# A change to a kernel

A Trainium2 kernel in raw Bass for eight cores. Each change is traced through the code before it is run; then its result is given, and at the end why.

## The inputs

From the reference program:

~~~python
kernel_name = 'mk_decoder_postln_d2_seqx_r8_21abf2'
~~~

The reference program's inputs, by name, type and shape, before any split over the cores:

~~~text
x: float32 [2, 512, 128]
ctx_768: float32 [2, 77, 96]
mask_1x1xSxS2_bk0: bool [1, 1, 512, 77]
L0_attn_ln_g: float32 [128]
L0_attn_ln_b: float32 [128]
L0_attn_Wq: float32 [128, 128]
L0_attn_bq: float32 [128]
L0_attn_Wk: float32 [128, 128]
L0_attn_bk: float32 [128]
L0_attn_Wv: float32 [128, 128]
L0_attn_bv: float32 [128]
L0_attn_Wo: float32 [128, 128]
L0_attn_bo: float32 [128]
L0_xattn_ln_gamma: float32 [128]
L0_xattn_ln_beta: float32 [128]
L0_xattn_Wq: float32 [128, 1024]
L0_xattn_Wkv: float32 [96, 2048]
L0_xattn_Wo: float32 [1024, 128]
L0_xattn_bo: float32 [128]
L0_ffn_shared_w1: float32 [512, 128]
L0_ffn_shared_b1: float32 [512]
L0_ffn_shared_w2: float32 [128, 512]
L0_ffn_shared_b2: float32 [128]
L0_ffn_router_w: float32 [8, 128]
L0_ffn_router_b: float32 [8]
L0_ffn_spec_w1: float32 [8, 512, 128]
L0_ffn_spec_b1: float32 [8, 512]
L0_ffn_spec_w2: float32 [8, 128, 512]
L0_ffn_spec_b2: float32 [8, 128]
L1_attn_ln_w: float32 [128]
L1_attn_ln_b: float32 [128]
L1_attn_Wq: float32 [128, 128]
L1_attn_Wk: float32 [128, 128]
L1_attn_Wv: float32 [128, 256]
L1_attn_Wb: float32 [128, 4]
L1_attn_o_norm_w: float32 [64]
L1_attn_Wo: float32 [256, 128]
L1_xattn_Wq: float32 [128, 128]
L1_xattn_bq: float32 [128]
L1_xattn_Wk: float32 [96, 128]
L1_xattn_bk: float32 [128]
L1_xattn_Wv: float32 [96, 128]
L1_xattn_bv: float32 [128]
L1_xattn_Wo: float32 [128, 128]
L1_xattn_bo: float32 [128]
L1_xattn_ln_gamma: float32 [128]
L1_xattn_ln_beta: float32 [128]
L1_ffn_gate_w: float32 [8, 128]
L1_ffn_expert_gate: float32 [8, 352, 128]
L1_ffn_expert_up: float32 [8, 352, 128]
L1_ffn_expert_down: float32 [8, 128, 352]
L1_ffn_shared_gate: float32 [352, 128]
L1_ffn_shared_up: float32 [352, 128]
L1_ffn_shared_down: float32 [128, 352]
~~~

## The kernel

This version passes the check below. Parts that the changes do not touch are left out, as marked.

~~~python
import numpy as np
import concourse.bass as bass
from concourse import mybir
from contextlib import ExitStack
FP = mybir.dt.float32
U32 = mybir.dt.uint32
I32 = mybir.dt.int32
U8 = mybir.dt.uint8
F16 = mybir.dt.float16
BF16 = mybir.dt.bfloat16
ALU = mybir.AluOpType
ACT = mybir.ActivationFunctionType
AX = mybir.AxisListType
CORES = 8
P = 128
B, S, D = 2, 512, 128
HT = S // P
OT = HT - 1
CTX, CD = 77, 96
# ... lines 20 to 25 left out
E = 8
# ... lines 27 to 32 left out
GH, GK, GV = 4, 32, 64
# ... lines 34 to 37 left out
NM = HT * GH
EH = 16
EP = EH * CTX
EK = (EP + P - 1) // P
KQ = HT + 1
# ... lines 43 to 47 left out
MAGIC = float(0x5F3759DF)
# ... lines 49 to 65 left out
def program(nc, a):
    ctx = ExitStack()
    with ctx:
        def sb(name, shape, dt=FP):
            return ctx.enter_context(nc.sbuf_tensor(name, shape, dt))
        def sem(name):
            return ctx.enter_context(nc.semaphore(name))
        ps = ctx.enter_context(nc.psum_tensor("ps", [P, 8, 512], FP))
        ident = sb("ident", [P, P])
        tabs = sb("tabs", [P, TTOT])
        cols = sb("cols", [P, len(COLS)])
        valid = sb("valid", [P, HT])
        rows = sb("rows", [P, RTOT])
        spread = sb("spread", [CTX, EK * P])
        ctxT = sb("ctxT", [CD, CTX])
        mask_u8 = sb("mask_u8", [P, HT, CTX], U8)
        mask_b = sb("mask_b", [P, HT, CTX], BF16)
        ident_b = sb("ident_b", [P, P], BF16)
        wa = sb("wa", [P, 4, 128])
        wx = sb("wx", [P, 4 * XI])
        wxq, wxkv = wx[:, 0:XI], wx[0:CD, XI:3 * XI]
        wxo = wx[:, 3 * XI:4 * XI].rearrange("p (c d) -> p c d", c=8)
        cwf = sb("cwf", [P, NE * 2 * F0])
        cw = cwf[:, :].bitcast(F16).rearrange("p (s e f) -> p s e f", s=2, e=NE)
        fb1 = sb("fb1", [P, NE, C0])
        fb2 = sb("fb2", [E, 128])
        router = sb("router", [P, 2, E])
        wd = sb("wd", [P, 516])
        wdo = sb("wdo", [P, 2, 128])
        we = sb("we", [P, 2, 128])
        wekv = sb("wekv", [CD, 256])
# ... lines 97 to 101 left out
            return cols[:, COLS.index(n):COLS.index(n) + 1]
        z = sb("z", [P, HT, D])
        xT = sb("xT", [P, S])
        res = sb("res", [P, HT, D])
        pre = sb("pre", [P, HT, D])
        bn6 = sb("bn6", [P, B * HT, 6])
        bn2 = sb("bn2", [P, B * HT, 2])
        rt = sb("rt", [P, 3, 64])
        hid = sb("hid", [P, 2, C0, 512])
        sm = sb("sm", [P, 512])
        idx = sb("idx", [P, HT, 8], U32)
        comb = sb("comb", [P, HT, E])
        wscale = sb("wscale", [P, 1])
        unused = sb("unused", [P, 1])
        warm = sb("warm", [P, 512], F16)
        combT = sb("combT", [E, S])
        class Carve:
            def __init__(self, room, at, size):
                self.at, self.room, self.size = at, room, size
            def __call__(self, *dims):
                n = int(np.prod(dims))
                v = self.room[:, self.at:self.at + n]
                self.at += n
                assert self.at <= self.size, self.at
                names = " ".join(f"d{i}" for i in range(len(dims)))
                if len(dims) > 1:
                    v = v.rearrange(f"p ({names}) -> p {names}", **{f"d{i}": d for i, d in enumerate(dims) if i})
                return v
# ... lines 130 to 132 left out
        arena = sb("arena", [P, ARENA])
# ... lines 134 to 136 left out
        a_end = cut.at
# ... lines 138 to 140 left out
        assert cut.at >= a_end
# ... lines 142 to 146 left out
        b_end = cut.at
# ... lines 148 to 151 left out
        d_raw = cut(KQ, GH * GK)
        d_v = cut(HT, GH, GV)
        d_kq = cut(KQ, GH, GK)
        d_kb = cut(HT, GH, GK)
        d_r = cut(HT, GH, GV + GK)
        d_u = cut(HT, GH, GV)
        d_sq = d_u.rearrange("p t h w -> p (t h w)")[:, 0:KQ * GH * GK].rearrange("p (t n) -> p t n", t=KQ)
        d_w = cut(HT, GH * GK)
        d_S = cut(NC, GV)
        d_P = cut(GH, CH)
        d_o = d_r.rearrange("p t h w -> p (t h w)")[:, 0:GH * GV]
        d_osq = d_r.rearrange("p t h w -> p (t h w)")[:, GH * GV:2 * GH * GV]
        d_end = cut.at
# ... lines 165 to 170 left out
        d_m, d_X = cut(CT, HT * GK), cut(NM, CH)
# ... lines 172 to 174 left out
        assert cut.at <= INV_T[1]
        inv_a, inv_x = wx[:, 2048:2048 + HB * CH], wx[:, 3072:3072 + HB * CH]
        inv_back = inv_a.rearrange("p (j a m) -> p a m j", a=2, m=NM)
# ... lines 178 to 180 left out
        assert HT * GH * 96 <= KQ * GH * GK + HT * GH * GV
        d_g = flat[:, 0:HT * GH * 96].rearrange("p (t n) -> p t n", t=HT)
        d_L = flat[:, 2048:2048 + NM * CH].rearrange("p (m j) -> p m j", j=CH)
        d_oT = wx[:, 3 * S + P:3 * S + 3 * P].rearrange("p (w n) -> p w n", w=2)
        e_kv = sb("e_kv", [CTX, 272])
        e_k1 = sb("e_k1", [P, CTX])
        e_sq = sb("e_sq", [CTX, 128])
        VG = [(k, min(k + 3, EK)) for k in range(0, EK, 3)]
# ... lines 189 to 195 left out
        def s(name):
            if name not in sems:
                sems[name] = sem(name)
            return sems[name]
# ... lines 200 to 220 left out
        LATER_NAMES = [name for name, _, _ in LATER]
# ... lines 222 to 241 left out
        def per_head(u, at):
            o = at + UH * (u % 6)
            return sm[:, o:o + UH]
# ... lines 245 to 247 left out
                eng.wait_ge(s("c_split"), e + 1)
            else:
                eng.wait_ge(s("c_split_pool"), e - BY_DVE + 1)
        Y_BANK = [7] * (HT - 2) + [0, 1]
        def score_ps(u):
            return ps[:, 2 * (u % 2):2 * (u % 2) + 2, 0:UC * CTX].rearrange("p b (j k) -> p b j k", k=CTX)
        B_MAX, B_SUM, B_RS = 0, 208, 448
        RTILES = (HT, 1)
        def r_l(which):
            return sm[:, 64:64 + RTILES[which] * E].rearrange("p (t e) -> p t e", e=E)
        def r_e(which):
# ... lines 259 to 264 stand in the diff
        block = ctx.enter_context(nc.Block())
        @block.sync
        def _(sp):
            for name, dst, src in LOADS:
                sp.dma_start(dst, src).then_inc(s("in_" + name), 16)
            for e in range(NE):
                if e >= CSTAGES:
                    c_done(sp, e - CSTAGES)
                sp.dma_start(c_stage[e % CSTAGES], a["cw"][:, e, :]).then_inc(s("in_cw%d" % (e % CSTAGES)), 16)
                if e == NE - 1:
                    for name, dst, src in LATER:
                        sp.dma_start(dst, src).then_inc(s("in_later"), 16)
            for e in range(NE):
                if e < 2:
                    c_done(sp, 4 + e)
                else:
                    sp.wait_ge(s("f_split"), e - 1)
                sp.dma_start(f_stage[:, e % 2, :], a["fw"][:, e, :]).then_inc(s("in_fw%d" % (e % 2)), 16)
            sp.wait_ge(s("out_ready"), 1)
            sp.dma_start(a["out"], res[:, OT, :]).then_inc(s("stored"), 16)
            sp.wait_ge(s("stored"), 16)
# ... lines 286 to 293 stand in the diff
                                        ALU.mult).then_inc(s("b_prob"), 1)
            def c_scale(e):
                pool.wait_ge(s("c_whigh"), e + 1)
                stage = c_stage[e % CSTAGES]
                nc.gpsimd.tensor_tensor(stage, stage, wscale[:, 0:1].to_broadcast([P, 2 * F0]), ALU.mult).then_inc(
                    s("c_scaled"), 1)
            def c_low_part(e):
                pool.wait_ge(s("c_scaled"), e - BY_DVE + 1)
                nc.gpsimd.tensor_tensor(cw[:, 1, e, :], c_stage[e % CSTAGES], cw[:, 0, e, :],
                                        ALU.subtract).then_inc(s("c_split_pool"), 1)
            for e in range(BY_DVE, CSTAGES):
                c_scale(e)
                c_low_part(e)
            for u in range(UNITS):
                weigh(u)
# ... lines 309 to 320 stand in the diff
            nc.gpsimd.tensor_tensor(d_r[:, :, :, 0:GV], d_v, b4.to_broadcast([P, HT, GH, GV]), ALU.mult)
            nc.gpsimd.tensor_tensor(d_r[:, :, :, GV:96], d_kq[:, 0:HT, :, :],
                                    b4.to_broadcast([P, HT, GH, GK]), ALU.mult).then_inc(s("d_r"), 1)
            pool.wait_ge(s("d_inv"), 1)
            pool.wait_ge(s("d_pt"), 1)
            nc.gpsimd.tensor_tensor(d_P, d_P, tab("low_incl").unsqueeze(1).to_broadcast([P, GH, CH]),
                                    ALU.mult).then_inc(s("d_causal"), 1)
            need(pool, "wdo", "cols")
# ... lines 329 to 348 stand in the diff
                act.wait_ge(s("turned"), use + 1)
                kw = {}
                if g:
                    kw["scale"] = col(g)
                if b:
                    kw["bias"] = col(b)
                nc.scalar.activation(xT[:, 0:w] if dst is None else dst, ps[:, TURN_BANK[use], 0:w], ACT.Identity,
                                     **kw).then_inc(s("xT_ready"), 1)
            def high_c(e):
                act.wait_ge(s("in_cw%d" % (e % CSTAGES)), 16 * (e // CSTAGES + 1))
                nc.scalar.activation(cw[:, 0, e, :], c_stage[e % CSTAGES], ACT.Copy, scale=WS).then_inc(
                    s("c_whigh"), 1)
            def high_f(e):
                act.wait_ge(s("in_fw%d" % (e % 2)), 16 * (e // 2 + 1))
                nc.scalar.activation(fw[:, 0, e, :], f_stage[:, e % 2, :], ACT.Copy, scale=WS).then_inc(
# ... lines 364 to 366 left out
            act.wait_ge(s("w_scale"), 1)
# ... lines 368 to 377 left out
            for g in range(2):
                act.wait_ge(s("b_kv_ps"), g + 1)
                for k in range(2):
                    q = slice(XD * k, XD * k + XD)
                    ins = nc.scalar.activation(
                        b_kT[q, 4 * g:4 * g + 4, k, :],
                        ps[q, 6 + g, 0:4 * CTX].rearrange("p (c n) -> p c n", c=4), ACT.Copy)
# ... lines 385 to 387 left out
            for g in range(2, 4):
                act.wait_ge(s("b_kv_ps"), g + 1)
                nc.scalar.activation(b_v[0:CTX, 512 * (g - 2):512 * (g - 2) + 512], ps[0:CTX, 4 + g, :],
                                     ACT.Copy).then_inc(s("b_kv"), 1)
            need(act, "wxo")
            nc.scalar.activation(b_wo[:, 0], wxo, ACT.Copy, scale=WS).then_inc(s("b_whigh"), 1)
# ... lines 394 to 402 left out
            for i in range(NI):
                if i == 0:
                    for r in range(0, QUERIES, 2):
                        act.wait_ge(s("b_ring"), r + 1)
                        nc.scalar.activation(b_q[:, r, :], ps[:, 4 + r % 4, :], ACT.Copy,
                                             scale=XD ** -0.5).then_inc(s("b_even"), 1)
                u = i - LAG
                if 0 <= u < UNITS:
                    h = UH * (u % 2)
                    act.wait_ge(s("b_ring"), QUERIES + 2 * u + 1)
                    nc.scalar.activation(b_pT[0:CTX, h:h + UC, :], ps[0:CTX, 4, :].rearrange("p (j n) -> p j n", j=UC),
                                         ACT.Copy).then_inc(s("b_even"), 1)
                if 1 <= i <= UNITS:
                    b_exp(i - 1)
                for u in b_heads(i):
                    c = UC * (u % 2)
                    act.wait_ge(s("b_pv"), u + 1)
                    nc.scalar.activation(b_oT[:, u // 2 % 2, 0, c:c + UC],
                                         ps[:, 6 + u % 2, :].rearrange("p (c n) -> p c n", n=128),
                                         ACT.Copy, scale=HS).then_inc(s("b_high"), 1)
                if 2 <= i < 2 + NE - CSTAGES:
                    high_c(CSTAGES + i - 2)
            def split_x(which, w, dst):
                use = (F, H)[which]
                act.wait_ge(s("turned"), use + 1)
                nc.scalar.activation(dst[:, 0, :], ps[:, TURN_BANK[use], 0:w], ACT.Copy, scale=XS).then_inc(
# ... lines 429 to 436 left out
            for g in range(NE):
                if g >= 2:
                    act.wait_ge(s("c_y"), g - 1)
                for c in range(C0 + 1):
# ... lines 441 to 446 left out
                    if c >= 1:
                        act.wait_ge(s("c_h"), C0 * g + c)
                        nc.scalar.activation(hp[:, g % 2, 0, c - 1, :], hid[:, g % 2, c - 1, :], ACT.Copy,
                                             scale=HS).then_inc(s("c_high"), 1)
                if g == 0:
                    act.wait_ge(s("r_gap"), 1)
                    r_gap = sm[:, 300:300 + HT]
                    nc.scalar.activation(r_gap, r_gap, ACT.Tanh, scale=0.5).then_inc(s("r_tanh"), 1)
                if g == 1:
                    act.wait_ge(s("c_combT_ps"), 1)
                    nc.scalar.activation(combT[:, :], ps[0:E, 6, :], ACT.Copy, scale=WS * HS).then_inc(
# ... lines 458 to 464 left out
            nc.scalar.activation(e_kv[:, 0:256], ps[0:CTX, 7, 0:256], ACT.Copy).then_inc(s("e_kv"), 1)
# ... lines 466 to 474 left out
            nc.scalar.activation(beta, ps[:, 6, 0:NM], ACT.Tanh, scale=0.5).then_inc(s("d_tanh"), 1)
            act.wait_ge(s("d_v_ps"), 1)
            nc.scalar.activation(d_v.rearrange("p (a t) h w -> p a (t h w)", a=2), ps[:, 0:2, :], ACT.Silu).then_inc(
                s("d_vsilu"), 1)
            for w, bank in ((0, 4), (2, 6)):
                act.wait_ge(s("d_turn_ps"), 1 + w // 2)
                n = slice(0, S) if w == 0 else slice(P * OT, S)
                nc.scalar.activation(d_T[:, w, n], ps[:, bank, 0:n.stop - n.start], ACT.Copy).then_inc(
                    s("d_turn"), 1)
            act.wait_ge(s("d_ab"), 1)
            nc.scalar.activation(d_P, ps[:, 0:GH, P * OT + 2 * CH:P * OT + 3 * CH], ACT.Copy).then_inc(s("d_pt"), 1)
            need(act, "tabs")
# ... lines 487 to 499 stand in the diff
            act.wait_ge(s("d_halves"), 1)
            nc.scalar.activation(d_X[:, :, HB:CH], inv_back[:, 1], ACT.Copy, scale=half_of[:, 1:2]).then_inc(
                s("d_half"), 1)
            for t in range(2):
                act.wait_ge(s("d_first_ps"), t + 1)
                nc.scalar.activation(d_vb[:, t, :], ps[:, t, 0:GH * 96], ACT.Copy).then_inc(s("d_first_act"), 1)
            for t in range(2):
                act.wait_ge(s("d_taken_ps"), t + 1)
                nc.scalar.activation(d_g[:, t, :], ps[:, 4 + t, 0:GH * 96], ACT.Copy).then_inc(s("d_taken_act"), 1)
            for e in (6, 7):
# ... lines 510 to 512 left out
            nc.scalar.activation(d_w[:, 0:2, :].rearrange("p t (h k) -> p t h k", h=GH), uw[:, :, :, GV:96], ACT.Copy)
            nc.scalar.activation(d_u[:, 0:2], uw[:, :, :, 0:GV], ACT.Copy).then_inc(s("d_uw"), 1)
            act.wait_ge(s("d_wT_ps"), 1)
            nc.scalar.activation(d_wT, ps[:, 4, 0:P], ACT.Copy).then_inc(s("d_wT"), 1)
            act.wait_ge(s("d_mt"), 1)
            nc.scalar.activation(d_m[:, 0:2, :], ps[:, 0:2, 0:HT * GK], ACT.Copy, scale=-1.0).then_inc(s("d_m"), 1)
            high_f(8)
            act.wait_ge(s("d_o_ps"), 1)
            for w in range(2):
                if w == 1:
                    act.wait_ge(s("d_on"), 1)
                nc.scalar.activation(d_osq.rearrange("p (h w) -> p h w", h=GH)[:, 2 * w:2 * w + 2],
                                     ps[:, 2 * w:2 * w + 2, GV:2 * GV], ACT.Square).then_inc(s("d_osq"), 1)
            act.wait_ge(s("d_oT_ps"), 1)
            nc.scalar.activation(d_oT, ps[:, 5, 0:2 * P].rearrange("p (w n) -> p w n", w=2), ACT.Copy).then_inc(
# ... lines 528 to 531 left out
            nc.scalar.activation(z[:, 0, :], ps[:, 1, 0:P], ACT.Square, accum_out=rt[:, 0, 48:49]).then_inc(s("e_qsq"), 1)
            act.wait_ge(s("e_q_ps"), 1)
            nc.scalar.activation(e_q, ps[:, 2, 0:P], ACT.Copy).then_inc(s("e_q"), 1)
# ... lines 535 to 541 left out
            nc.scalar.activation(e_oT, ps[:, 7, 0:P], ACT.Copy).then_inc(s("e_oT"), 1)
            split_x(1, P, f_xs)
            def f_high(g):
# ... lines 545 to 547 left out
                nc.scalar.activation(f_hp[:, g % FS, 0], f_hid[:, g % FS], ACT.Copy).then_inc(s("f_high"), 1)
# ... lines 549 to 561 left out
        def _(dve):
            done = [0]
            def link(ins, between=None):
                done[0] += 1
                ins.then_inc(s("dve_chain"), 1)
                at = done[0]
                if between:
                    between()
                dve.wait_ge(s("dve_chain"), at)
            def inv_sqrt(v, y, w, between=None):
                link(nc.vector.tensor_scalar(y.bitcast(I32), v.bitcast(I32), -0.5, MAGIC, ALU.mult, ALU.add))
                link(nc.vector.tensor_tensor(w, y, y, ALU.mult))
                link(nc.vector.scalar_tensor_tensor(w, w, 0.375 ** 0.5, v, ALU.mult, ALU.mult))
                link(nc.vector.scalar_tensor_tensor(w, w, -1.25 / 0.375 ** 0.5, w, ALU.add, ALU.mult))
                link(nc.vector.scalar_tensor_tensor(y, w, 1.875, y, ALU.add, ALU.mult))
                if between:
                    between()
# ... lines 579 to 584 stand in the diff
                nc.vector.tensor_scalar(part, v, guard, 0.375 ** 0.5, op, ALU.mult)
                link(nc.vector.tensor_scalar(V, v, guard, None, op))
                link(nc.vector.tensor_scalar(y.bitcast(I32), V.bitcast(I32), -0.5, MAGIC, ALU.mult, ALU.add))
                link(nc.vector.tensor_scalar(w, y, y, part, ALU.mult, ALU.mult))
                link(nc.vector.scalar_tensor_tensor(w, w, -1.25 / 0.375 ** 0.5, w, ALU.add, ALU.mult))
                link(nc.vector.scalar_tensor_tensor(y, w, 1.875, y, ALU.add, ALU.mult))
                link(nc.vector.tensor_scalar(w, y, y, half, ALU.mult, ALU.mult))
                link(nc.vector.scalar_tensor_tensor(y, w, 1.5, y, ALU.add, ALU.mult))
                return y
            def stats(src, t0, t1, at=0):
                for t in range(t0, t1):
                    ins = nc.vector.bn_stats(bn6[:, at + t, :], src[:, t, :])
                return ins
            def means(t0, t1):
                for t in range(t0, t1):
                    ins = nc.vector.bn_aggr(bn2[:, t, :], bn6[:, t, :])
                link(ins)
            def apply(src, dst, y, t0=0, t1=HT, at=0, tell=False):
                for t in range(t0, t1):
                    ins = nc.vector.tensor_scalar(dst[:, t, :], src[:, t, :], bn2[:, at + t, 0:1], y[:, t - t0:t - t0 + 1],
                                                  ALU.subtract, ALU.mult)
                    if tell:
                        ins.then_inc(s("z_ready"), 1)
                return ins
            EPS = 1e-5
            def norm(src, dst, t0=0, t1=HT, known=0, tell=False):
                link(stats(src, t0 + known, t1))
                means(t0, t1)
                v, w, y = (rt[:, k, 0:t1 - t0] for k in range(3))
                link(nc.vector.tensor_scalar(v, bn2[:, t0:t1, 1], EPS, None, ALU.add))
                inv_sqrt(v, y, w)
                return apply(src, dst, y, t0, t1, tell=tell)
# ... lines 617 to 631 stand in the diff
                return row(n).unsqueeze(1).to_broadcast([P, k, ROFF[n][1]])
            def shift(bank):
                L, Ex, m = r_l(1), r_e(1), sm[:, 300:301]
                dve.wait_ge(s("r_logit"), 2)
                link(nc.vector.tensor_copy(L, ps[:, bank, 0:E].rearrange("p (t e) -> p t e", e=E)))
                link(nc.vector.tensor_reduce(m, L, AX.X, ALU.max))
                nc.vector.tensor_tensor(Ex, L, m.unsqueeze(2).to_broadcast([P, 1, E]),
                                        ALU.subtract).then_inc(s("r_shift"), 1)
            def r_top(n):
                return sm[:, 320:320 + n * E].rearrange("p (t e) -> p t e", e=E)
            def likeliest(n, L):
# ... lines 643 to 646 left out
            def which_ones(n, L, between=None):
                top, at = r_top(n), sm[:, 352:352 + n * E].rearrange("p (t e) -> p t e", e=E)
                for t in range(n):
                    ins = nc.vector.max_index(idx[:, t, :], top[:, t, :], L[:, t, :])
                link(ins, between)
                link(nc.vector.tensor_copy(at, idx[:, 0:n, :]))
                return at
            def place(which, at):
                n = RTILES[which]
                top = r_top(n)
                iota = tab("iota").unsqueeze(1).to_broadcast([P, n, E])
                hit = [sm[:, o:o + n * E].rearrange("p (t e) -> p t e", e=E) for o in (384, 416)]
                for k in range(2):
                    ins = nc.vector.tensor_tensor(hit[k], iota, at[:, :, k:k + 1].to_broadcast([P, n, E]), ALU.is_equal)
                link(ins)
                for k in range(2):
                    ins = nc.vector.tensor_tensor(hit[k], hit[k], top[:, :, k:k + 1].to_broadcast([P, n, E]), ALU.mult)
# ... lines 664 to 666 left out
            r_gap = sm[:, 300:300 + HT]
# ... lines 668 to 674 left out
            def route_by_gap():
                at = which_ones(HT, r_l(0))
# ... lines 677 to 680 left out
                place(0, at)
            def route(eps, beside):
                L, Ex = r_l(1), r_e(1)
                den, total, inv, two, weight = (sm[:, o:o + n] for o, n in ((448, E), (300, 1), (308, 1), (312, 1),
# ... lines 685 to 687 left out
                at = which_ones(1, L, beside[0])
# ... lines 689 to 694 left out
                link(nc.vector.tensor_tensor(L, Ex, inv.unsqueeze(2).to_broadcast([P, 1, E]), ALU.mult), beside[2])
                likeliest(1, L)
                top = r_top(1)
                link(nc.vector.tensor_tensor(two, top[:, :, 0], top[:, :, 1], ALU.add))
                link(nc.vector.tensor_scalar(two, two, eps, WS * HS, ALU.add, ALU.mult))
                link(nc.vector.reciprocal(weight, two), beside[3])
                link(nc.vector.tensor_tensor(top[:, :, 0:2], top[:, :, 0:2],
                                             weight.unsqueeze(2).to_broadcast([P, 1, 2]), ALU.mult))
                place(1, at)
            nc.vector.memset(warm[:, :], 0.0).then_inc(s("warm"), 1)
            need(dve, "x")
            stats(res, 0, HT)
# ... lines 707 to 715 stand in the diff
            nc.vector.tensor_tensor(a_zo, z[:, :, :], a_zo, ALU.subtract).then_inc(s("z_ready"), HT)
            need(dve, "rows")
            nc.vector.scalar_tensor_tensor(pre[:, :, :], res[:, :, :], 2.0, rowb("a_bo", HT), ALU.mult, ALU.add)
            dve.wait_ge(s("a_q"), 1)
            dve.wait_ge(s("a_kd_ps"), 1)
            nc.vector.tensor_tensor(a_prod, a_q, ps[:, 1, :], ALU.mult).then_inc(s("a_prod"), 1)
            dve.wait_ge(s("a_th"), 1)
            link(nc.vector.tensor_scalar(a_th, a_th, 0.5, -0.5, ALU.mult, ALU.add))
            dve.wait_ge(s("a_vd_ps"), 1)
            dve.wait_ge(s("a_v_ps"), 1)
            link(nc.vector.tensor_tensor(a_th, a_th, ps[:, 2, :], ALU.mult))
# ... lines 727 to 791 left out
            for t in (OT - 1, OT):
                b_add(t)
            dve.wait_ge(s("b_yadd"), HT)
            norm(pre, res, known=OT - 1, tell=True)
# ... lines 796 to 830 left out
                    link(nc.vector.tensor_tensor(pre[:, :, :], ps[:, 6, :].rearrange("p (t d) -> p t d", t=HT),
                                                 pre[:, :, :], ALU.add))
                if g in F_BESIDE_C:
                    split_f(F_BESIDE_C.index(g))
            norm_twice(pre, res, z)
            nc.vector.tensor_tensor(pre[:, OT, :], res[:, OT, :], res[:, OT, :], ALU.add)
            o, kv = ROFF["e_bk"][0], rt[0:CTX, 0, 48:49]
            nc.vector.memset(e_kv[:, 256:272], 1.0)
            dve.wait_ge(s("e_kv"), 1)
            link(nc.vector.tensor_tensor(e_kv[:, 0:256], e_kv[:, 0:256], rows[0:CTX, o:o + 256], ALU.add))
            link(nc.vector.scalar_tensor_tensor(e_sq[:, :], e_kv[:, 0:128], 1.0, e_kv[:, 0:128], ALU.mult, ALU.mult,
# ... lines 842 to 848 stand in the diff
                need(dve, "valid")
                link(nc.vector.tensor_scalar(beta, beta, 0.5, 0.5, ALU.mult, ALU.add))
                nc.vector.tensor_tensor(b3, b3, valid[:, :].unsqueeze(2).to_broadcast([P, HT, GH]), ALU.mult)
# ... lines 852 to 859 stand in the diff
            nc.vector.tensor_tensor(d_kb, d_kq[:, 0:HT, :, :], b3.unsqueeze(3).to_broadcast([P, HT, GH, GK]),
                                    ALU.mult).then_inc(s("d_norm"), 1)
            dve.wait_ge(s("d_turn_ps"), 3)
            nc.vector.tensor_copy(d_T[:, 1, :], ps[:, 5, :]).then_inc(s("d_turn"), 1)
            low = tab("low16")[:, CH - 1:CH]
            nc.vector.tensor_scalar(half_of[:, 0:1], low, -1.0, None, ALU.mult)
            nc.vector.tensor_scalar(half_of[:, 1:2], low, 1.0, None, ALU.add).then_inc(s("d_halves"), 1)
            dve.wait_ge(s("d_gram"), 1)
            grams = bass.AP(tensor=ps[:, :, :].tensor, offset=0,
                            ap=[[8 * 512, P], [1, HB], [CH, 2], [P, NM]])
            nc.vector.transpose(inv_a, grams).then_inc(s("d_ab"), 1)
# ... lines 871 to 875 left out
            def at(room, off, *dims):
                buf, base = rooms[room]
                row_len = int(np.prod(buf.shape[1:]))
                whole = buf[tuple(slice(None) for _ in buf.shape)]
                return bass.AP(tensor=whole.tensor, offset=base + off, ap=[[row_len, P]] + [list(d) for d in dims])
            for sz in (2, 4, 8):
# ... lines 882 to 884 left out
                for second in range(2):
                    todo, off = [], 0
                    for p0 in range(0, sz, w):
                        if second:
# ... lines 889 to 891 left out
                            out = at("x", sz * CH + CH * p0, (step, g), (CH, ni), (1, nk))
                        else:
# ... lines 894 to 896 left out
                            out = at("t", p0, (sz * sz, g), (sz, ni), (1, nk))
                        prod = "p", off, nk * nj, nj, 1, ni * nk * nj
                        def piece(v, n):
                            room, o, si, sk, sj, sg = v
                            if g > ni:
                                return at(room, o + si * n, (sg, g), (sk, nk), (sj, nj))
                            return at(room, o + sg * n, (si, ni), (sk, nk), (sj, nj))
# ... lines 904 to 906 left out
                        todo.append((out, at("p", off, (nj, g * ni * nk), (1, nj))))
# ... lines 908 to 912 left out
            nc.vector.transpose(inv_a, at("x", 0, (CH, HB), (0, 2), (1, HB))).then_inc(s("d_inv"), 1)
# ... lines 914 to 929 left out
            nc.vector.tensor_copy(d_w[:, 2:HT, :].rearrange("p t (h k) -> p t h k", h=GH), uw[:, :, :, GV:96])
            nc.vector.tensor_copy(d_u[:, 2:HT], uw[:, :, :, 0:GV]).then_inc(s("d_uw"), 1)
            dve.wait_ge(s("d_mt"), 1)
            nc.vector.tensor_scalar(d_m[:, 2:CT, :], ps[:, 2:CT, 0:HT * GK], -1.0, None, ALU.mult).then_inc(s("d_m"), 1)
            for n in range(NC - 1):
                step = ps[:, SB[n % len(SB)], GV * (n // len(SB)):GV * (n // len(SB)) + GV]
                dve.wait_ge(s("d_step"), n + 1)
                if n == 0:
                    ins = nc.vector.tensor_copy(d_S[:, 1, :], step)
                else:
                    ins = nc.vector.tensor_tensor(d_S[:, n + 1, :], step, d_S[:, n, :], ALU.add)
                ins.then_inc(s("d_state"), 1)
# ... lines 942 to 948 stand in the diff
                    dve.wait_ge(s("d_osq"), 1)
                nc.vector.tensor_copy(d_o.rearrange("p (h w) -> p h w", h=GH)[:, 2 * w:2 * w + 2],
# ... lines 951 to 958 stand in the diff
                                                    yy[:, h:h + 1], pre[:, OT, :], ALU.mult, ALU.add))
# ... lines 960 to 966 stand in the diff
            split_f(8)
            dve.wait_ge(s("e_pv"), 1)
            den = rt[:, 0, 16:32]
            link(nc.vector.reciprocal(den, ps[:, 6, 128:144]))
            nc.vector.tensor_tensor(e_o.rearrange("p (h d) -> p h d", h=EH),
                                    ps[:, 6, 0:128].rearrange("p (h d) -> p h d", h=EH),
                                    den.unsqueeze(2).to_broadcast([P, EH, D // EH]), ALU.mult).then_inc(s("e_o"), 1)
            dve.wait_ge(s("e_y"), 1)
            y = ps[:, 2, 256:384]
# ... lines 976 to 982 stand in the diff
            link(nc.vector.tensor_copy(pre[:, OT, :], res[:, OT, :]))
            low_x(1, P, f_xs)
            shift(1)
            def f_acc(g):
                dve.wait_ge(s("f_y"), g + 1)
                gather(g, 6 + g % 2, (OT,), 1.0 / (WS * HS)).then_inc(s("f_acc"), 1)
                dve.wait_ge(s("f_acc"), g + 1)
            def f_h(g):
                dve.wait_ge(s("f_silu"), g + 1)
                dve.wait_ge(s("f_up_ps"), g + 1)
                h = f_hid[:, g % FS].rearrange("p c n -> p (c n)")
# ... lines 994 to 1009 left out
        def _(pe):
# ... lines 1011 to 1016 left out
            def keep_warm(n, bank, w=512, at=0, start=True):
                for _ in range(n):
                    mm(ps[:, bank, at:at + w], warm[:, 0:128], warm[:, 0:w], start=start, stop=True,
# ... lines 1020 to 1066 left out
            def b_scores(u):
# ... lines 1068 to 1075 left out
                for b in range(2):
                    bank = 2 * (u % 2) + b
                    mm(ps[:, bank, 0:UC * CTX], ident_b[:, :],
                       mask_b[:, t, :].unsqueeze(1).to_broadcast([P, UC, CTX]), start=True, stop=False,
# ... lines 1080 to 1106 left out
            def b_project(t):
                if t == 0:
                    pe.wait_ge(s("b_wo"), 1)
                for k in range(8):
                    if t < OT and k == 0 or t == OT and k == UC:
# ... lines 1112 to 1135 left out
            for t in (OT - 1, OT):
# ... lines 1137 to 1201 left out
            mm(ps[:, 5, 0:128], xT[:, P * OT:S], wd[:, 0:128], start=True, stop=True).then_inc(s("d_q_ps"), 1)
# ... lines 1203 to 1224 left out
            for h in range(GH):
                q = slice(GK * h, GK * h + GK)
                for t in range(HT):
                    for c in range(CT):
                        n, o = 128 * t + CH * c, 128 * t
                        ins = mm(ps[CH * c:CH * c + CH, h, o:o + CH], d_T[q, 0, n:n + CH], d_T[q, 1, n:n + CH],
                                 start=True, stop=True, tile_position=(GK * h, CH * c))
                        ins = mm(ps[CH * c:CH * c + HB, h, o + CH:o + CH + HB], d_T[q, 0, n + HB:n + CH],
                                 d_T[q, 1, n + HB:n + CH], start=True, stop=True, tile_position=(GK * h, CH * c))
                        if t == OT:
                            ins = mm(ps[CH * c:CH * c + CH, h, o + 2 * CH:o + 3 * CH], d_T[q, 0, n:n + CH],
                                     d_T[q, 2, n:n + CH], start=True, stop=True, tile_position=(GK * h, CH * c))
            ins.then_inc(s("d_gram"), 1)
# ... lines 1238 to 1251 stand in the diff
            pe.wait_ge(s("d_half"), 2)
            def in_chunks(out, left, right, start, stop):
                for h in range(GH):
                    for c in range(CT):
                        q = slice(CH * c, CH * c + CH)
                        ins = mm(out[q, 96 * h:96 * h + 96], left(h)[q, :], right[q, 96 * h:96 * h + 96],
                                 start=start(h), stop=stop, tile_position=(CH * c, CH * c), skip_group_check=True)
                return ins
            for t in range(HT):
                in_chunks(ps[:, t, :], lambda h: d_X[:, HT * h + t, :], d_r[:, t].rearrange("p h w -> p (h w)"),
# ... lines 1262 to 1268 stand in the diff
                          lambda h: True, True).then_inc(s("d_taken_ps"), 1)
            for t in range(HT):
                pe.wait_ge(s("d_taken_act" if t < 2 else "d_taken_dve"), t % 2 + 1)
                in_chunks(ps[:, t, :], lambda h: d_X[:, HT * h + t, :], d_g[:, t, :],
                          lambda h: False, True).then_inc(s("d_uw_ps"), 1)
            keep_warm(W[17], 7)
            pe.wait_ge(s("d_uw"), 2)
            nc.tensor.transpose(ps[:, 4, 0:128], d_w[:, OT, :], ident[:, :]).then_inc(s("d_wT_ps"), 1)
            for c in range(CT):
                q = slice(CH * c, CH * c + CH)
                for t in range(HT):
                    for h in range(GH):
                        ins = mm(ps[GK * h:GK * h + GK, c, GK * t:GK * t + GK], d_w[q, t, GK * h:GK * h + GK],
                                 d_kq[q, t, h, :], start=True, stop=True, tile_position=(CH * c, GK * h))
            ins.then_inc(s("d_mt"), 1)
            def d_new(n):
                t, c = divmod(n, CT)
                q, o = slice(CH * c, CH * c + CH), GV * (n // len(SB))
                for h in range(GH):
                    ins = mm(ps[GK * h:GK * h + GK, SB[n % len(SB)], o:o + GV], d_kq[q, t, h, :], d_u[q, t, h, :],
                             start=(n < len(SB)), stop=(n == 0), tile_position=(CH * c, GK * h),
                             skip_group_check=True)
                return ins
            def d_against_state(n):
                c = n - CT * OT
                for w, side in enumerate((d_wT[:, CH * c:CH * c + CH], d_T[:, 2, CH * n:CH * n + CH])):
                    for h in range(GH):
                        k = slice(GK * h, GK * h + GK)
                        ins = mm(ps[CH * c:CH * c + CH, h, GV * w:GV * w + GV], side[k, :], d_S[k, n, :],
                                 start=(w == 0), stop=(w == 0), tile_position=(GK * h, CH * c),
# ... lines 1299 to 1307 left out
            for n in range(1, NC - 1):
                t, c = divmod(n, CT)
                o = GV * (n // len(SB))
                pe.wait_ge(s("d_state"), n)
                for h in range(GH):
                    k = slice(GK * h, GK * h + GK)
                    ins = mm(ps[k, SB[n % len(SB)], o:o + GV], d_m[k, c, GK * t:GK * t + GK], d_S[k, n, :],
                             start=False, stop=True, tile_position=(GK * h, GK * h), skip_group_check=True)
# ... lines 1316 to 1318 left out
                if n >= CT * OT:
                    d_against_state(n)
                keep_warm(W[9] if n < CT * OT else W[21], SB[(n + 2) % len(SB)], 2 * P, 2 * P, False)
# ... lines 1322 to 1326 left out
            for h in range(GH):
                for c in range(CT):
                    q = slice(CH * c, CH * c + CH)
                    ins = mm(ps[q, h, GV:2 * GV], d_P[q, h, :], d_u[q, OT, h, :], start=False, stop=True,
# ... lines 1331 to 1340 left out
            for h in range(GH):
                q, w = slice(GV * (h % 2), GV * (h % 2) + GV), h // 2
                ins = mm(ps[:, Y_HEAD[h % 2], P * w:P * w + P], d_oT[q, w, :], wdo[q, w, :],
                         start=True, stop=True, tile_position=(GV * (h % 2), 0))
# ... lines 1345 to 1349 left out
            turn(EX, res, (OT,))
# ... lines 1351 to 1363 left out
            mm(ps[:, 2, 256:384], ident[:, :], pre[:, OT, :], start=True, stop=False)
            pe.wait_ge(s("e_vb"), len(VG))
# ... lines 1366 to 1376 left out
            turn(H, res, (OT,))
# ... lines 1378 to 1412 left out
def tables():
# ... lines 1414 to 1426 left out
    tabs = np.concatenate([np.asarray(t[n], np.float32) for n, _ in TABS], 1)
    spread = (np.arange(CTX)[:, None] == r[None, :] % CTX) & (r[None, :] < EP)
    return tabs, spread.astype(np.float32)
def kernel(**inputs):
# ... lines 1431 to 1442 left out
    same = {
        "ident": np.eye(P, dtype=np.float32), "tabs": tabs, "spread": spread,
        "cols": np.stack([i[n] for n in ("L0_attn_ln_g", "L0_attn_ln_b", "L0_attn_bq", "L0_attn_bv",
                                         "L0_xattn_ln_gamma", "L0_xattn_ln_beta", "L1_attn_ln_w", "L1_attn_ln_b")]
                         + [cat([i["L1_attn_o_norm_w"]] * (P // GV))], 1),
# ... lines 1448 to 1469 left out
    for core in range(CORES):
        b, own = divmod(core, HT)
        after = P * (own + 1)
        def turned(v):
            return cat([v[after:], v[:after]])
        valid = np.broadcast_to(np.arange(HT) >= OT - own, (P, HT)).astype(np.float32)
# ... lines 1476 to 1485 left out
    return np.stack([r.results[core]["out_x"] for core in range(CORES)]).reshape(B, S, D)
~~~

## The check

Each version is built for the chip and then run in the instruction-level simulator with its race detector on. The run must end, and the outputs must be finite and agree with the reference within bounds. A version can fail by a data race, a semaphore race, a deadlock, NaN or inf, wrong values, a read of memory that it has not written, or a refusal by the build. The simulator fills memory that was never written with NaN and refuses most reads of bytes that still belong to an earlier tile. The race detector takes semaphore waits and drains, with what follows from them, as order. Queue order serves between TensorE's matmuls and transposes, except in the row-tile case below; on another engine it does not order a compute instruction's write after an earlier compute instruction's read, whatever the distance. It also counts as data races, when nothing orders them, two engines on one PSUM bank and 32-partition quadrant, reads included; two matmuls from different row tiles of one tiling mode into one bank and quadrant; and two Pool instructions in which different Q7 cores both read or both write the same 16 partitions, the cores being counted from each operand's start partition. A wait on an engine's compute instruction covers its earlier compute instructions. Most reads of SBUF or PSUM bytes last written under another tensor's name are refused, padding included.

## Change 1, to the kernel above

~~~diff
--- before.py
+++ after.py
@@ -259,6 +259,8 @@
             return sm[:, 160:160 + RTILES[which] * E].rearrange("p (t e) -> p t e", e=E)
         beta = sm[:, 128:128 + NM]
         half_of = sm[:, 480:482]
+        minus_half = sm[:, 484:485]
+        V_ONE, Y_ONE = rt[:, 0, 32:33], rt[:, 0, 36:37]
         SB = (4, 5, 6, 7)
         AHEAD = 4
         F_BESIDE_C = (1, 3, 5, 7)
@@ -286,8 +288,17 @@
         @block.gpsimd
         def _(pool):
             nc.gpsimd.memset(wscale[:, :], WS).then_inc(s("w_scale"), 1)
+            nc.gpsimd.memset(minus_half, -0.5).then_inc(s("w_scale"), 1)
             nc.gpsimd.memset(b_kT, 0.0).then_inc(s("b_zero"), 1)
-            pool.wait_ge(s("w_scale"), 1)
+            roots = [0]
+            def root(n, v=None, y=None):
+                pool.wait_ge(s("v_ready"), roots[0] + 1)
+                roots[0] += 1
+                v, y = rt[:, 0, 0:n] if v is None else v, rt[:, 2, 0:n] if y is None else y
+                nc.gpsimd.tensor_tensor(y, v, minus_half.to_broadcast([P, n]), ALU.pow).then_inc(s("v_root"), 1)
+            pool.wait_ge(s("w_scale"), 2)
+            root(B * HT)
+            root(2 * HT)
             def weigh(u):
                 pool.wait_ge(s("b_rs"), u + 1)
                 nc.gpsimd.tensor_tensor(unit(u), unit(u), per_head(u, B_RS).unsqueeze(2).to_broadcast([P, UH, CTX]),
@@ -309,12 +320,14 @@
                 e = CSTAGES + (u - 1) // 2
                 if u >= 1 and e < NE:
                     (c_scale if u % 2 else c_low_part)(e)
+            root(2 * HT)
             pool.wait_ge(s("c_acc"), NE)
             nc.gpsimd.memset(inv_x[:, :], 0.0).then_inc(s("d_zero"), 1)
             pool.wait_ge(s("d_zero"), 1)
             nc.gpsimd.memset(inv_x[:, 0:HB * CH:CH + 1], 1.0).then_inc(s("d_zero"), 1)
             nc.gpsimd.memset(d_L[:, :, 0:HB], 0.0)
             nc.gpsimd.memset(e_kT[:, EP:EK * P], 0.0).then_inc(s("d_zero"), 1)
+            root(KQ * GH)
             pool.wait_ge(s("d_norm"), 1)
             pool.wait_ge(s("d_vsilu"), 1)
             b4 = beta.rearrange("p (t h) -> p t h", t=HT).unsqueeze(3)
@@ -329,20 +342,24 @@
             nc.gpsimd.tensor_tensor(wdo[:, :, :], wdo[:, :, :],
                                     col("d_on").unsqueeze(1).to_broadcast([P, 2, 128]), ALU.mult).then_inc(
                 s("d_wdo"), 1)
-            pool.wait_ge(s("e_k1"), 1)
+            pool.wait_ge(s("e_side"), 1)
             nc.gpsimd.tensor_tensor(e_kT[:, 0:EP].rearrange("p (h k) -> p h k", k=CTX),
                                     e_k1[:, :].unsqueeze(1).to_broadcast([P, EH, CTX]),
                                     tab("ehead").unsqueeze(2).to_broadcast([P, EH, CTX]),
                                     ALU.mult).then_inc(s("e_kT"), 1)
             vm = tab("vmask").rearrange("p (k n) -> p k n", k=EK)
             for n, (k0, k1) in enumerate(VG):
-                pool.wait_ge(s("e_spread"), n + 1)
+                pool.wait_ge(s("e_side"), n + 2)
                 nc.gpsimd.tensor_tensor(e_vb[:, k0:k1, :], e_vb[:, k0:k1, :], vm[:, k0:k1, :],
                                         ALU.mult).then_inc(s("e_vb"), 1)
+            root(GH)
+            for _ in range(4):
+                root(1, V_ONE, Y_ONE)
             for g in range(NE - 1):
                 pool.wait_ge(s("f_high"), g + 1)
                 nc.gpsimd.tensor_tensor(f_hp[:, g % FS, 1], f_hid[:, g % FS], f_hp[:, g % FS, 0],
                                         ALU.subtract).then_inc(s("f_low"), 1)
+            root(1, V_ONE, Y_ONE)
         @block.scalar
         def _(act):
             def turn(use, g=None, b=None, dst=None, w=S):
@@ -487,13 +504,13 @@
             nc.scalar.activation(d_L.rearrange("p (h t) i -> p h t i", h=GH)[:, :, :, HB:CH],
                                  ps[:, 0:GH, :].rearrange("p h (t j) -> p h t j", t=HT)[:, :, :, HB:CH],
                                  ACT.Copy, scale=tab("low16")[:, CH - 1:CH]).then_inc(s("d_lower"), 1)
-            act.wait_ge(s("e_kT_ps"), 1)
-            nc.scalar.activation(e_k1[:, :], ps[:, 7, 256:256 + CTX], ACT.Copy).then_inc(s("e_k1"), 1)
+            act.wait_ge(s("e_side_ps"), 1)
+            nc.scalar.activation(e_k1[:, :], ps[:, 7, 256:256 + CTX], ACT.Copy).then_inc(s("e_side"), 1)
             for n, (k0, k1) in enumerate(VG):
-                act.wait_ge(s("e_vb_ps"), n + 1)
+                act.wait_ge(s("e_side_ps"), n + 2)
                 nc.scalar.activation(e_vb[:, k0:k1, :],
                                      ps[:, 4 + n % 2, 0:144 * (k1 - k0)].rearrange("p (k n) -> p k n", n=144),
-                                     ACT.Copy).then_inc(s("e_spread"), 1)
+                                     ACT.Copy).then_inc(s("e_side"), 1)
             for e in (4, 5):
                 high_f(e)
             act.wait_ge(s("d_inv"), 1)
@@ -579,6 +596,18 @@
                 link(nc.vector.tensor_tensor(w, y, y, ALU.mult))
                 link(nc.vector.scalar_tensor_tensor(w, w, -0.5, v, ALU.mult, ALU.mult))
                 link(nc.vector.scalar_tensor_tensor(y, w, 1.5, y, ALU.add, ALU.mult))
+            roots = [0]
+            def root(y, ins, between=None):
+                ins.then_inc(s("v_ready"), 1)
+                roots[0] += 1
+                at = roots[0]
+                if between:
+                    between()
+                dve.wait_ge(s("v_root"), at)
+                return y
+            def root_one(v, guard, op):
+                V, y = V_ONE, Y_ONE
+                return root(y, nc.vector.tensor_scalar(V, v, guard, None, op))
             def inv_sqrt_one(v, guard, op, n=P):
                 V, half, part, w, y = (rt[0:n, 0, 32 + k:33 + k] for k in range(5))
                 nc.vector.tensor_scalar(half, v, guard, -0.5, op, ALU.mult)
@@ -617,15 +646,15 @@
             def norm_own(tell=True):
                 link(stats(pre, OT, HT))
                 means(OT, HT)
-                y = inv_sqrt_one(bn2[:, OT, 1:2], EPS, ALU.add)
+                y = root_one(bn2[:, OT, 1:2], EPS, ALU.add)
                 return apply(pre, res, y, OT, HT, tell=tell)
             def norm_twice(src, dst, dst2):
                 link(stats(src, 0, HT))
                 means(0, HT)
-                v, w, y = (rt[:, k, 0:2 * HT] for k in range(3))
+                v, y = rt[:, 0, 0:2 * HT], rt[:, 2, 0:2 * HT]
                 nc.vector.tensor_scalar(v[:, 0:HT], bn2[:, 0:HT, 1], EPS, None, ALU.add)
-                link(nc.vector.tensor_scalar(v[:, HT:2 * HT], bn2[:, 0:HT, 1], 1.0 + EPS, EPS * EPS, ALU.mult, ALU.add))
-                inv_sqrt(v, y, w)
+                root(y, nc.vector.tensor_scalar(v[:, HT:2 * HT], bn2[:, 0:HT, 1], 1.0 + EPS, EPS * EPS, ALU.mult,
+                                                ALU.add))
                 apply(src, dst2, y[:, HT:2 * HT], tell=True)
                 link(apply(src, dst, y))
             def rowb(n, k):
@@ -707,9 +736,8 @@
             need(dve, "x_oth")
             link(stats(a_oth, 0, HT, HT))
             means(0, B * HT)
-            v, w, y = (rt[:, k, 0:B * HT] for k in range(3))
-            link(nc.vector.tensor_scalar(v, bn2[:, :, 1], EPS, None, ALU.add))
-            inv_sqrt(v, y, w)
+            v, y = rt[:, 0, 0:B * HT], rt[:, 2, 0:B * HT]
+            root(y, nc.vector.tensor_scalar(v, bn2[:, :, 1], EPS, None, ALU.add))
             apply(res, z, y, tell=True)
             link(apply(a_oth, a_zo, y[:, HT:2 * HT], at=HT))
             dve.wait_ge(s("z_ready"), HT)
@@ -842,7 +870,7 @@
                                                 accum_out=kv))
             y = inv_sqrt_one(kv, 1e-24, ALU.max, CTX)
             nc.vector.tensor_scalar(e_kv[:, 0:128], e_kv[:, 0:128], y, None, ALU.mult).then_inc(s("e_kn"), 1)
-            vv, ww, yy = (rt[:, k, 0:KQ * GH] for k in range(3))
+            vv, yy = rt[:, 0, 0:KQ * GH], rt[:, 2, 0:KQ * GH]
             b3 = beta.rearrange("p (t h) -> p t h", t=HT)
             def betas():
                 dve.wait_ge(s("d_tanh"), 1)
@@ -852,8 +880,8 @@
             dve.wait_ge(s("d_qksq"), 1)
             link(nc.vector.tensor_reduce(vv, d_sq.rearrange("p t (h k) -> p (t h) k", k=GK), AX.X, ALU.add))
             nc.vector.tensor_scalar(vv[:, 0:NM], vv[:, 0:NM], 1e-6, None, ALU.add)
-            link(nc.vector.tensor_scalar(vv[:, NM:], vv[:, NM:], 1e-6, float(GK), ALU.add, ALU.mult))
-            inv_sqrt(vv, yy, ww, between=betas)
+            root(yy, nc.vector.tensor_scalar(vv[:, NM:], vv[:, NM:], 1e-6, float(GK), ALU.add, ALU.mult),
+                 between=betas)
             nc.vector.tensor_tensor(d_kq.rearrange("p t h k -> p (t h) k"), d_raw.rearrange("p t (h k) -> p (t h) k", k=GK),
                                     yy.unsqueeze(2).to_broadcast([P, KQ * GH, GK]), ALU.mult).then_inc(s("d_kqn"), 1)
             dve.wait_ge(s("d_kqn"), 1)
@@ -942,7 +970,7 @@
                 dve.wait_ge(s("d_state"), n + 1)
             dve.wait_ge(s("d_ws"), 1)
             nc.vector.tensor_tensor(d_u[:, OT], d_u[:, OT], ps[:, 0:GH, 0:GV], ALU.subtract).then_inc(s("d_u"), 1)
-            vv, ww, yy = (rt[:, k, 0:GH] for k in range(3))
+            vv, yy = rt[:, 0, 0:GH], rt[:, 2, 0:GH]
             dve.wait_ge(s("d_o_ps"), 1)
             for w in (1, 0):
                 if w == 0:
@@ -951,8 +979,7 @@
                                       ps[:, 2 * w:2 * w + 2, GV:2 * GV]).then_inc(s("d_on"), 1)
             dve.wait_ge(s("d_osq"), 2)
             link(nc.vector.tensor_reduce(vv, d_osq.rearrange("p (h w) -> p h w", h=GH), AX.X, ALU.add))
-            link(nc.vector.tensor_scalar(vv, vv, 1.0 / GV, 1e-5, ALU.mult, ALU.add))
-            inv_sqrt(vv, yy, ww)
+            root(yy, nc.vector.tensor_scalar(vv, vv, 1.0 / GV, 1e-5, ALU.mult, ALU.add))
             dve.wait_ge(s("d_y"), 1)
             for h in range(GH):
                 link(nc.vector.scalar_tensor_tensor(pre[:, OT, :], ps[:, Y_HEAD[h % 2], P * (h // 2):P * (h // 2) + P],
@@ -960,7 +987,7 @@
             norm_own()
             qp, vv = ps[:, 1, 0:P], rt[:, 0, 48:49]
             dve.wait_ge(s("e_qsq"), 1)
-            yy = inv_sqrt_one(vv, 1e-24, ALU.max)
+            yy = root_one(vv, 1e-24, ALU.max)
             nc.vector.tensor_scalar(e_qs, qp, yy, (D // EH) ** -0.5, ALU.mult, ALU.mult).then_inc(s("e_qs"), 1)
             nc.vector.tensor_tensor(pre[:, OT, :], qp, row("e_bo"), ALU.add).then_inc(s("e_base"), 1)
             link(nc.vector.tensor_tensor(res[:, OT, :], res[:, OT, :], row("e_b"), ALU.add))
@@ -976,7 +1003,7 @@
             link(nc.vector.bn_stats(bn6[:, OT, :], y))
             means(OT, HT)
             nc.vector.scalar_tensor_tensor(z[:, OT, :], y, bn2[:, OT, 0:1], row("e_g"), ALU.subtract, ALU.mult)
-            y = inv_sqrt_one(bn2[:, OT, 1:2], EPS, ALU.add)
+            y = root_one(bn2[:, OT, 1:2], EPS, ALU.add)
             link(nc.vector.scalar_tensor_tensor(pre[:, OT, :], z[:, OT, :], y, res[:, OT, :], ALU.mult, ALU.add))
             norm_own()
             dve.wait_ge(s("z_ready"), TILES_BEFORE[H] + 1)
@@ -1238,14 +1265,14 @@
             keep_warm(W[19], 6)
             pe.wait_ge(s("e_kn"), 1)
             nc.tensor.transpose(ps[:, 7, 256:256 + CTX], e_kv[:, 0:128], ident[0:CTX, 0:CTX]).then_inc(
-                s("e_kT_ps"), 1)
+                s("e_side_ps"), 1)
             for n, (k0, k1) in enumerate(VG):
                 if n >= 2:
-                    pe.wait_ge(s("e_spread"), n - 1)
+                    pe.wait_ge(s("e_side"), n)
                 for k in range(k0, k1):
                     ins = mm(ps[:, 4 + n % 2, 144 * (k - k0):144 * (k - k0) + 144],
                              spread[:, 128 * k:128 * k + 128], e_kv[:, 128:272], start=True, stop=True)
-                ins.then_inc(s("e_vb_ps"), 1)
+                ins.then_inc(s("e_side_ps"), 1)
             keep_warm(W[8], 6)
             pe.wait_ge(s("d_r"), 1)
             pe.wait_ge(s("d_pt"), 1)
@@ -1262,7 +1289,7 @@
                           lambda h: h == 0, False).then_inc(s("d_first_ps"), 1)
             pe.wait_ge(s("d_lower"), 1)
             pe.wait_ge(s("d_zero"), 3)
-            pe.wait_ge(s("e_spread"), len(VG))
+            pe.wait_ge(s("e_side"), len(VG) + 1)
             for t in range(HT):
                 pe.wait_ge(s("d_first_act" if t < 2 else "d_first_dve"), t % 2 + 1)
                 in_chunks(ps[:, 4 + t, :], lambda h: d_L[:, HT * h + t, :], d_vb[:, t, :],
~~~

### Trace

1. The diff, hunk by hunk.
- Names: `minus_half = sm[:, 484:485]`; `V_ONE`, `Y_ONE` at columns 32 and 36 of `rt[:, 0]`.
- Pool head: a second memset on `w_scale`, and a helper `root` (wait `v_ready`, pow, increment `v_root`), called for 8 and 8 columns.
- Pool later: `root(2 * HT)` after the `weigh` loop, `root(KQ * GH)`, `root(GH)`, four single roots, and one more after the `f_low` loop. `e_k1` and `e_spread` waits become `e_side` 1 and n+2.
- Activation: waits on `e_side_ps` 1 and n+2, increments on `e_side`.
- Vector: helpers `root` and `root_one`. They replace `inv_sqrt` in the first norm, `norm_twice`, the q/k norm and the o norm, and replace `inv_sqrt_one` in `norm_own`, the e q norm and the e output norm.
- Tensor: increments `e_side_ps`; waits `e_side` n and `len(VG) + 1`.

2. `w_scale` now rises twice, both times from Pool memsets in queue order. Activation waits for 1, which the `wscale` memset meets. Can the second increment meet it wrongly? A later completion on the same engine covers the earlier one, as the check states. Pool waits for 2 before its first pow, so `minus_half` is written and ordered at that point.

3. Root handshake. Vector's n-th call increments `v_ready` to n, and Pool's n-th waits for n. Pool raises `v_root` to n and Vector waits for n before using y. In the first norm v is `rt[:, 0, 0:8]` and y is `rt[:, 2, 0:8]` on both sides. In `norm_twice` two writes fill v, and only the second increments; a wait on an engine's compute instruction covers its earlier compute instructions, so both halves are ready. The next rewrite of v follows Vector's `v_root` wait, so the write-after-read is ordered.

4. Count and widths. Pool's order is 8, 8, 8, 20, 4, then four singles, then one single. Vector's printed order is: first norm (8), an earlier `norm_twice` in left-out lines (8), `norm_twice(pre, res, z)` after C (8), vv with KQ·GH = 20, vv with GH = 4, then `norm_own`, `root_one` for q, `root_one` for the e output, `norm_own`. These last are the four singles. The final single would be the closing `norm_own`, which is left out. The widths agree where printed. The key norm keeps `inv_sqrt_one` and asks nothing of Pool.

5. Can Pool's order deadlock? The third root comes after all `weigh`, `c_scale` and `c_low_part` calls and before `c_acc`. Vector asks for it after C, and Pool has already produced its share of C's split operands. `root(GH)` comes after the `e_vb` products, which need `e_side` from Activation and `e_kn` from Vector; Vector issues `e_kn` before the o norm. The four singles precede the `f_low` loop, and F needs the last of those norms first. No cycle is seen in the printed lines.

6. Merged semaphores. EP = 1232 and EK = 10, so VG has 4 groups. `e_side_ps` reaches 1 at the transpose and 2..5 at the groups; Activation waits 1, then 2..5. `e_side` reaches 1 after `e_k1` and 2..5 after the copies. At n = 2 Tensor needs group 0's copy out of bank 4, which is value 2, and it waits for n = 2. At n = 3 it needs value 3 and waits 3. The last wait, 5, covers all four. Each semaphore has a single incrementing engine, so this part closes.

7. `betas` runs between `v_ready` and the `v_root` wait. It touches `beta` (`sm` from column 128) and `valid`, not vv or yy. It closes.

8. Does anybody else write `sm` column 484 while `minus_half` must live? Its last read is the last root of the kernel. `per_head(u, at)` returns `sm[:, o:o + UH]` with `o = at + UH * (u % 6)`, and B_RS = 448. UH's definition is left out, but printed shapes fix it. Bank 4 holding 512 columns as `(j n)` with j = UC goes beside `"p (c n) -> p c n", n=128` for a slice of UC chunks, so UC = 4. `score_ps` gives two banks of UC heads to a unit, so UH = 8.

9. Run the units. u = 0 uses columns 448..455, u = 1 uses 456..463, u = 3 uses 472..479, u = 4 uses 480..487, u = 5 uses 488..495, and u = 6 returns to 448. Two units serve each row tile (`u // 2 % 2`, `c = UC * (u % 2)`), so with HT = 4 there are 8 units and u = 4 occurs. `weigh(4)` waits `b_rs` ≥ 5 and reads `per_head(4, B_RS)` as the reciprocal sums. Those values must therefore have been written to 480..487, column 484 included, before it.

10. Is `minus_half` set again afterwards? The only write of -0.5 is the memset at Pool's head. `half_of` in columns 480:482 is safe because it is written later, in phase D. `minus_half` is written before phase B and read after it.

11. Is it a race instead? Roots 1 and 2 read column 484, and Vector waits for their `v_root` before going on to phase B. Unit 4's reciprocal write therefore follows those reads. Pool waits `b_rs` 5 in `weigh(4)` before its third root. Both directions are ordered, so the overwrite is deterministic.

12. Effect. The third `root(2 * HT)` computes v to the power of a softmax reciprocal sum, a positive number at most about 1, instead of v^-0.5. `norm_twice(pre, res, z)` then scales `res` and `z` wrongly. The q/k, o and later layer norms suffer the same. v is positive there, so the pow itself yields finite values.

13. Could the error grow to inf? The keys of phase D are no longer unit length, so the chunk inverse and the state recurrence can grow. Weight magnitudes are left out, so this remains possible and not shown.

14. Weighing. The handshake and the merged semaphores hold. The certain fault is the overlap of `sm[:, 484:485]` with unit 4's B_RS slot, which is met at the third root on every schedule. The forecast is finite wrong values, with overflow in the recurrence as the main alternative.

Verdict before the run: it gives wrong values (chance of passing: 4 in 100).

### Result

The version produced NaN or inf.

~~~text
NonfiniteError: ps has 32 nan elements, 0.09765625%
~~~

## Trying a fix

Steps 8 to 12 found it: unit 4's `B_RS` slot covers `sm` column 484. The 32 nan elements of 32768 read from `ps` are likely step 13's growth. The exponent needs a column that no softmax slot reaches, such as one outside `sm`; printed lines never use `rt[:, 1]` beyond column 19.

~~~diff
--- before.py
+++ after.py
@@ -260,5 +260,5 @@
         beta = sm[:, 128:128 + NM]
         half_of = sm[:, 480:482]
-        minus_half = sm[:, 484:485]
+        minus_half = rt[:, 1, 63:64]
         V_ONE, Y_ONE = rt[:, 0, 32:33], rt[:, 0, 36:37]
         SB = (4, 5, 6, 7)
~~~

With `minus_half` in `rt[:, 1, 63:64]`, no softmax slot reaches it, and every root reads -0.5. Printed scratch in that plane stops at column 19, and no new SBUF is needed. The count of roots and the merged semaphores stay as traced. What remains is a left-out line that uses this column, a left-out root out of step, or a fault hidden by the early stop; a pass is likely. Chance of passing: 86 in 100.

The patched version passed the check.

The pass confirms that moving `minus_half` clears the failure, though it was not run on a chip. It cures the fault, adds no wait and keeps the whole change. The freedom of `rt` column 63 was a guess about left-out lines, which the pass bears out. The growth reading was another, which the pass leaves unproven. "Stops at column 19" describes the older code: in plane 1 the failing version's only printed scratch, `w` in `norm`, ends at column 3.

## Why change 1 failed

The code supplies the rule: a constant written once must sit in bytes that nobody rewrites before its last reader. Before the change no printed line kept a constant in `sm` across phase B, and the replaced roots were computed by Vector with their constants as immediates.

The overwrite is ordered data flow, so a chip would compute with the wrong exponent as well (not run); whether it shows NaN there is not established.

The trace in hindsight. Steps 8 to 11 reached the overlap correctly. The definition of `UH` and the line that writes the reciprocal sums are left out, so the overlap was inferred from printed shapes and from what `weigh` reads; the pass with only the constant moved bears it out. The miss is in the weighing of step 14. Step 12's "the pow itself yields finite values" speaks of one pow and not of what is built on it. Step 13 rightly left growth as "possible and not shown", because weight magnitudes are left out. The forecast nevertheless preferred finite values.

What was not followed is the direction of the error. `root(yy, ...)` feeds `d_kq` for 20 columns. An exponent of the opposite sign enlarges every vector whose squared length exceeds one, where the correct one shrinks it. The printed loop `for n in range(1, NC - 1)` then multiplies `d_m` into `d_S` chunk after chunk, on top of an inverse built by repeated products. That chain was the place to weigh overflow more heavily, although the printed code does not give the magnitudes and the runs do not show where the first nonfinite value arose.

Step 12's bound of about 1 on the reciprocal sum also rests on lines that are not printed. The patched version moved only the constant and passed, which supports the trace's view that the handshake and the merged semaphores hold.

To carry over. When a change parks a long-lived constant in a shared scratch tensor, run every rotating index of that tensor up to the constant's last reader. If the corrupted value sets a normalisation ahead of an inverse or recurrence, follow its growth before choosing finite wrong values over NaN.
